# Feed-forward tail: block exponents for the hidden-layer quantiser, with the rounding constant moved from VectorE to ScalarE

A Trainium2 kernel in raw Bass, reviewed for correctness before it was run.

## The reference

~~~python
import numpy as np
import jax
import jax.numpy as jnp
def _softmax(x, axis=-1):
    return jax.nn.softmax(x, axis=axis)
def _gelu(x):
    return jax.nn.gelu(x, approximate=True)
def _silu(x):
    return jax.nn.silu(x)
def _sigmoid(x):
    return jax.nn.sigmoid(x)
def _layernorm(x, axis=-1, eps=1e-05):
    m = jnp.mean(x, axis=axis, keepdims=True)
    v = jnp.var(x, axis=axis, keepdims=True)
    return (x - m) / jnp.sqrt(v + eps)
def _scatter_add(tgt, idx, src, axis=0):
    return tgt.at[idx].add(src)
def _segment_sum(src, seg, n):
    return jax.ops.segment_sum(src, seg, n)
kernel_name = 'mk_xattn_ffn_d1_seqx_r4_0b0915'
def setup_inputs(seed: int=0):
    np.random.seed(seed)
    _w = jnp.asarray
    def _rec_inputs():
        import jax
        import jax.numpy as jnp
        _rk = jax.random.key(seed)
        x = -0.0002928 + 1 * jax.random.normal(jax.random.fold_in(_rk, 1), (16, 128, 256), jnp.float32)
        _lenS = 128 - jax.random.randint(jax.random.fold_in(_rk, 7), (16,), 0, max(1, 128 // 4) + 1, jnp.int32)
        _lenS2 = 128 - jax.random.randint(jax.random.fold_in(_rk, 8), (16,), 0, max(1, 128 // 4) + 1, jnp.int32)
        _ctx_1024P = jax.random.normal(jax.random.fold_in(_rk, 11), (16, 16, 256), jnp.float32)
        _ctx_1024c = jax.random.dirichlet(jax.random.fold_in(_rk, 511), 0.3 * jnp.ones((16,), jnp.float32), (16, 128))
        _ctx_1024t = jnp.einsum('bsk,bkd->bsd', _ctx_1024c, _ctx_1024P)
        _ctx_1024t = _ctx_1024t * jax.lax.rsqrt(jnp.mean(jnp.square(_ctx_1024t)) + 1e-12) * 0.953939
        ctx_1024 = -1.39393e-06 + 0.999914 * (_ctx_1024t + 0.3 * jax.random.normal(jax.random.fold_in(_rk, 611), (16, 128, 256), jnp.float32))
        return (x, ctx_1024)
    x, ctx_1024 = _rec_inputs()
    def _L0_xattn_setup():
        import jax, jax.numpy as jnp
        import numpy as np
        N_HEADS = 16
        EMBED = 256
        HEAD_DIM = EMBED // N_HEADS
        key = jax.random.key(seed)
        ks = jax.random.split(key, 11)
        B, S, E = (2, 512, EMBED)
        s = 1.0 / np.sqrt(E)
        return {'q': jax.random.normal(ks[0], (B, S, E), jnp.float32), 'k': jax.random.normal(ks[1], (B, S, E), jnp.float32), 'v': jax.random.normal(ks[2], (B, S, E), jnp.float32), 'Wq': jax.random.normal(ks[3], (E, E), jnp.float32) * s, 'bq': jax.random.normal(ks[4], (E,), jnp.float32) * s, 'Wk': jax.random.normal(ks[5], (E, E), jnp.float32) * s, 'bk': jax.random.normal(ks[6], (E,), jnp.float32) * s, 'Wv': jax.random.normal(ks[7], (E, E), jnp.float32) * s, 'bv': jax.random.normal(ks[8], (E,), jnp.float32) * s, 'Wp': jax.random.normal(ks[9], (E, E), jnp.float32) * s, 'bp': jax.random.normal(ks[10], (E,), jnp.float32) * s}
    _L0_xattn_all = _L0_xattn_setup()
    _L0_xattn_in = {k: v for k, v in _L0_xattn_all.items() if k in ('Wq', 'bq', 'Wk', 'bk', 'Wv', 'bv', 'Wp', 'bp')}
    del _L0_xattn_all
    def _L0_ffn_setup():
        import jax, jax.numpy as jnp
        import numpy as np
        B, S, N_EMBD = (4, 1024, 256)
        HIDDEN = 4 * N_EMBD
        M_BITS_FC = 3
        M_BITS_PROJ = 3
        BLOCK_K = 32
        def block_quant(v, m_bits, bk):
            *lead, K = v.shape
            vb = v.reshape(*lead, K // bk, bk)
            amax = jnp.max(jnp.abs(vb), axis=-1, keepdims=True)
            tiny = jnp.asarray(2.0 ** (-126), v.dtype)
            e = jnp.floor(jnp.log2(jnp.maximum(amax, tiny)))
            scale = jnp.exp2(e - m_bits)
            q = jnp.round(vb / scale) * scale
            q = vb + jax.lax.stop_gradient(q - vb)
            return q.reshape(v.shape)
        def lowprec_linear(x, w, b, m_bits, bk):
            xq = block_quant(x, m_bits, bk)
            wq = block_quant(w, m_bits, bk)
            return jnp.einsum('bsk,nk->bsn', xq, wq) + b
        key = jax.random.key(seed)
        k0, k1, k2 = jax.random.split(key, 3)
        x = jax.random.normal(k0, (B, S, N_EMBD), jnp.float32)
        w_fc = jax.random.normal(k1, (HIDDEN, N_EMBD), jnp.float32) * (1.0 / np.sqrt(N_EMBD))
        b_fc = jnp.zeros((HIDDEN,), jnp.float32)
        w_proj = jax.random.normal(k2, (N_EMBD, HIDDEN), jnp.float32) * (1.0 / np.sqrt(HIDDEN))
        b_proj = jnp.zeros((N_EMBD,), jnp.float32)
        return {'x': x, 'w_fc': w_fc, 'b_fc': b_fc, 'w_proj': w_proj, 'b_proj': b_proj}
    _L0_ffn_all = _L0_ffn_setup()
    _L0_ffn_in = {k: v for k, v in _L0_ffn_all.items() if k in ('w_fc', 'b_fc', 'w_proj', 'b_proj')}
    del _L0_ffn_all
    return {'x': x, 'ctx_1024': ctx_1024, 'L0_xattn_Wq': _L0_xattn_in['Wq'], 'L0_xattn_bq': _L0_xattn_in['bq'], 'L0_xattn_Wk': _L0_xattn_in['Wk'], 'L0_xattn_bk': _L0_xattn_in['bk'], 'L0_xattn_Wv': _L0_xattn_in['Wv'], 'L0_xattn_bv': _L0_xattn_in['bv'], 'L0_xattn_Wp': _L0_xattn_in['Wp'], 'L0_xattn_bp': _L0_xattn_in['bp'], 'L0_ffn_w_fc': _L0_ffn_in['w_fc'], 'L0_ffn_b_fc': _L0_ffn_in['b_fc'], 'L0_ffn_w_proj': _L0_ffn_in['w_proj'], 'L0_ffn_b_proj': _L0_ffn_in['b_proj']}
def reference(x, ctx_1024, L0_xattn_Wq, L0_xattn_bq, L0_xattn_Wk, L0_xattn_bk, L0_xattn_Wv, L0_xattn_bv, L0_xattn_Wp, L0_xattn_bp, L0_ffn_w_fc, L0_ffn_b_fc, L0_ffn_w_proj, L0_ffn_b_proj):
    import jax
    import jax.numpy as jnp
    def _L0_xattn_ref(q, k, v, Wq, bq, Wk, bk, Wv, bv, Wp, bp):
        import jax, jax.numpy as jnp
        import numpy as np
        N_HEADS = 16
        EMBED = 256
        HEAD_DIM = EMBED // N_HEADS
        B, Sq, E = q.shape
        Skv = k.shape[1]
        qh = q @ Wq.T + bq
        kh = k @ Wk.T + bk
        vh = v @ Wv.T + bv
        qh = qh.reshape(B, N_HEADS, Sq, HEAD_DIM)
        kh = kh.reshape(B, N_HEADS, Skv, HEAD_DIM)
        vh = vh.reshape(B, N_HEADS, Skv, HEAD_DIM)
        scale = 1.0 / jnp.sqrt(jnp.float32(HEAD_DIM))
        scores = jnp.einsum('bhqd,bhkd->bhqk', qh, kh) * scale
        causal = jnp.triu(jnp.ones((Sq, Sq), bool), k=1)
        scores = jnp.where(causal, -jnp.inf, scores)
        attn = jax.nn.softmax(scores, axis=-1)
        out = jnp.einsum('bhqk,bhkd->bhqd', attn, vh)
        out = out.reshape(B, Sq, E)
        return out @ Wp.T + bp
    def _L0_ffn_ref(x, w_fc, b_fc, w_proj, b_proj):
        import jax, jax.numpy as jnp
        import numpy as np
        B, S, N_EMBD = (4, 1024, 256)
        HIDDEN = 4 * N_EMBD
        M_BITS_FC = 3
        M_BITS_PROJ = 3
        BLOCK_K = 32
        def block_quant(v, m_bits, bk):
            *lead, K = v.shape
            vb = v.reshape(*lead, K // bk, bk)
            amax = jnp.max(jnp.abs(vb), axis=-1, keepdims=True)
            tiny = jnp.asarray(2.0 ** (-126), v.dtype)
            e = jnp.floor(jnp.log2(jnp.maximum(amax, tiny)))
            scale = jnp.exp2(e - m_bits)
            q = jnp.round(vb / scale) * scale
            q = vb + jax.lax.stop_gradient(q - vb)
            return q.reshape(v.shape)
        def lowprec_linear(x, w, b, m_bits, bk):
            xq = block_quant(x, m_bits, bk)
            wq = block_quant(w, m_bits, bk)
            return jnp.einsum('bsk,nk->bsn', xq, wq) + b
        h = lowprec_linear(x, w_fc, b_fc, M_BITS_FC, BLOCK_K)
        h = jax.nn.gelu(h, approximate=False)
        return lowprec_linear(h, w_proj, b_proj, M_BITS_PROJ, BLOCK_K)
    x = x + _L0_xattn_ref(_layernorm(x, axis=-1), ctx_1024, ctx_1024, L0_xattn_Wq, L0_xattn_bq, L0_xattn_Wk, L0_xattn_bk, L0_xattn_Wv, L0_xattn_bv, L0_xattn_Wp, L0_xattn_bp)
    x = x + _L0_ffn_ref(_layernorm(x, axis=-1), L0_ffn_w_fc, L0_ffn_b_fc, L0_ffn_w_proj, L0_ffn_b_proj)
    return x
_drawn_inputs = setup_inputs
def setup_inputs(seed=0):
    import zlib
    import numpy as np
    out = dict(_drawn_inputs(seed))
    spreads = {'L0_ffn_b_fc': (0.0, 0.1), 'L0_ffn_b_proj': (0.0, 0.1)}
    factors = {}
    for name, (base, spread) in spreads.items():
        noise = np.random.default_rng([zlib.crc32(name.encode()), seed]).standard_normal(out[name].shape)
        drawn = base * np.exp(spread * noise) if base else spread * noise
        out[name] = jnp.asarray(drawn.astype(out[name].dtype))
    for name, factor in factors.items():
        out[name] = (out[name] * factor).astype(out[name].dtype)
    return out
~~~

## The kernel before

This version passed the check below.

Parts that the change does not touch are left out, as marked.

~~~python
from contextlib import ExitStack
import concourse.bass as bass
from concourse import mybir
B, S, E = 16, 128, 256
NH, HD = 16, 16
HID, BLK, MBITS = 1024, 32, 3
P = 128
RPH = S // NH
NJ = E // HD
NPAIR = B // 2
PT = 2 * S
KC = E // P
EPS = 1e-5
BIG = 1e30
SCALE = HD ** -0.5
TINY = 2.0 ** -126
MAGIC = 1.5 * 2.0 ** (23 - MBITS)
NG, NM = 4, 4
NW = 4
def build_program(nc, x, ctx, Wq, bq, Wk, bk, Wv, bv, Wp, bp, w_fc, b_fc, w_proj, b_proj, out):
    f32, bf16, i32 = mybir.dt.float32, mybir.dt.bfloat16, mybir.dt.int32
    ALU, ACT, AX = mybir.AluOpType, mybir.ActivationFunctionType, mybir.AxisListType
    x_v = x.rearrange("b s e -> s b e")
    ctx_v = ctx.rearrange("b s e -> s b e")
    out_v = out.rearrange("b s e -> s b e")
    es = ExitStack()
    with es:
        def sb(name, shape, dt=f32):
            return es.enter_context(nc.sbuf_tensor(name, shape, dt))
        def sem(name):
            return es.enter_context(nc.semaphore(name))
        ident_f = sb("ident_f", [P, P])
        ident_b = sb("ident_b", [P, P], bf16)
        ones_b = sb("ones_b", [65, P], bf16)
        mask_q = sb("mask_q", [P, 2, P], bf16)
        col_i = sb("col_i", [P, P], i32)
        col_f = sb("col_f", [P, P])
        colt_i = sb("colt_i", [P, P], i32)
        colt_f = sb("colt_f", [P, P])
        row_i = sb("row_i", [P, 1], i32)
        row_lo = sb("row_lo", [P, 1], i32)
        row_hi = sb("row_hi", [P, 1], i32)
        row_f = sb("row_f", [P, 1])
        rlo_f = sb("rlo_f", [P, 1])
# ... lines 45 to 52 left out
        BP, BF, BO, BN = 0, E, E + HID, 2 * E + HID
# ... lines 54 to 56 left out
        bpart = sb("bpart", [65, BN], bf16)
        fc_rows = sb("fc_rows", [P, HID // P, E])
        pj_rows = sb("pj_rows", [P, KC, HID])
        fc_q = sb("fc_q", [P, HID // P, E], bf16)
        pj_q = sb("pj_q", [P, KC, HID], bf16)
        wfcT = sb("wfcT", [P, KC, HID], bf16)
        wpjT = sb("wpjT", [P, HID // P, E], bf16)
        w_amax = sb("w_amax", [P, HID * KC // BLK // 4])
        w_exp = sb("w_exp", [P, HID * KC // BLK // 4])
        w_mag = [sb(f"w_mag{n}", [P, HID * KC // BLK]) for n in range(2)]
        X = sb("X", [P, B, E])
        XQ = sb("XQ", [P, B, E], bf16)
# ... lines 69 to 77 left out
        QS = [sb(f"QS{n}", [P, NJ // KC * P]) for n in range(2)]
        KS = [sb(f"KS{n}", [P, NJ // KC * P]) for n in range(2)]
        QC = [sb(f"QC{n}", [P, 2 * NM, P]) for n in range(2)]
        VS = [sb(f"VS{n}", [P, NJ // KC * P // 2]) for n in range(2)]
# ... lines 82 to 87 left out
        probT = sb("probT", [P, 4, 2, 2, P])
        oT = sb("oT", [P, NJ, 2, 4, RPH])
        oden = [sb(f"oden{n}", [P, NG, KC, 2, P // NG]) for n in range(2)]
        lden = sb("lden", [P, KC * 2 * P])
        rden = sb("rden", [P, KC * 2 * P])
        den1 = sb("den1", [P, 2 * PT // NG // NM])
        rden1 = sb("rden1", [P, 2 * PT // NG // NM])
        off1 = lden
        off2 = sb("off2", [P, KC * 2 * P])
        nout = sb("nout", [P, KC * 2 * P])
        onrm = sb("onrm", [P, KC, 2, P])
        st2 = sb("st2", [P, 2, 6])
        mv2 = sb("mv2", [P, 2, 2])
        ve2 = sb("ve2", [P, 2])
        rs2 = sb("rs2", [P, 2])
        xn2 = sb("xn2", [P, 2, E])
        xr2 = sb("xr2", [P, 2, E])
        x_amax = sb("x_amax", [P, 2 * E // BLK])
        x_exp = sb("x_exp", [P, 2 * E // BLK])
        x_mag = sb("x_mag", [P, 2 * E // BLK])
        xqT = [sb(f"xqT{n}", [P, KC, P], bf16) for n in range(2)]
        hrn = [sb(f"hrn{n}", [P, HID]) for n in range(2)]
        hq = [sb(f"hq{n}", [P, HID], bf16) for n in range(2)]
        h_amax = sb("h_amax", [P, HID // BLK])
        h_exp = sb("h_exp", [P, HID // BLK])
        h_mag = [sb(f"h_mag{n}", [P, HID // BLK]) for n in range(2)]
        hqT = [sb(f"hqT{n}", [P, HID // P, P], bf16) for n in range(2)]
        res = [m[:, 0:E] for m in full[0:2]]
        s_banks = es.enter_context(nc.psum_tensor("s_banks", [P, NG, 512], f32))
        bank = [s_banks[:, n, :] for n in range(NG)]
        bank += [es.enter_context(nc.psum_tensor(f"bank{n}", [P, 512], f32)) for n in range(4, 8)]
        t_bank, work0, work1, out_b = bank[4:8]
        down_b, exp_b = bank[6], bank[7]
        names = """x0_in x1_in x_in c0_in c1_in wq_in wk_in wv_in wp_in bias_in brow_in fc_in pj_in
            iota v1_set qs_set warm perm_set row_cast col_cast row_bits wT_in wT_out wp_permuted b_parts b_moved ones_set
            bpart_set bn1 ag1 eps1 pow1 xn_ready tx_done tx_copied tc_done tc_copied
            proj_done proj_copied q_stacked k_stacked v_stacked q_apart bias_scaled
            s_done max_done exp_done pt_done pt_copied av_done v_done v_copied
            o_copied o_moved den_moved rden_out rden_moved lden_done rden_done newton onrm_done y_done y_copied
            bn2 ag2 eps2 pow2 xn2_done amax2 exp2 mag2 round2 xq_done
            w_amax_done w_exp_done w_mag_done w_round fc_ready wtr_done wtr_copied
            tq_done tq_copied f1_done gelu_done h_amax_done h_exp_done h_mag_done h_round hq_done
            th_done th_copied f2_done f2_copied res_done last_res stored0 stored1""".split()
        sm = {n: sem(n) for n in names}
        def quant_exp(eng, dst, src):
            return eng.tensor_scalar(dst.bitcast(i32), src.bitcast(i32), 0x7F800000, None, ALU.bitwise_and)
        def quant_mag(eng, dst, src):
            return eng.tensor_scalar(dst, src, TINY, MAGIC, ALU.max, ALU.mult)
        LAST_OUT = 5
        def hid_b(par):
            return s_banks[:, 2 * par:2 * par + 2, :]
        def apart():
            nc.vector.memset(tick[:, :], 0.0)
        def blocks(ap):
            return ap.rearrange("p (k b) -> p k b", b=BLK)
        def spread(ap, n):
            return ap.unsqueeze(2).to_broadcast([P, n, BLK])
        def v_heads(m):
            return slice(m, m + NM * (P - 1) + 1, NM)
        def y_bank(p):
            return out_b if p == NPAIR - 1 else work1 if p > NPAIR - 4 else work0
        def c_bank(p):
            return out_b if p == 0 else work1
        def x_bank(p):
            return t_bank if p == 0 else work1
        def proj_bank(p, t):
            return work0 if p else (work0, work1, out_b)[t]
        def half_bank(n):
            return bank[5 - n]
        def weight_bank(n):
            return work1 if n == 1 else work0
        def q_bank(t):
            return work0[:, t * P:(t + 1) * P] if t < 2 else t_bank[:, 0:P]
        def pt_bank(k):
            return t_bank
        block = es.enter_context(nc.Block())
        scratch = nc.dram_tensor("rden_scratch", (NG * 8 * P,), f32, kind="Internal").ap()
        def steps(eng, step):
            for i in range(NPAIR):
                step(i, i % 2, i == 0, i == NPAIR - 1)
        def ahead(i):
            return type(i) is not int or i < NPAIR - 2
        def tiles(eng, tile):
            for t in range(B):
                tile(t, t % 2, t == 0, t == B - 1)
        @block.sync
        def _(sp):
            for t, (W, arrived) in enumerate(((Wk, sm["wk_in"]), (Wq, sm["wq_in"]), (Wv, sm["wv_in"]))):
                for c in range(KC):
                    sp.dma_start(w_rows[:, t, c, :],
                                 W.rearrange("(j c d) e -> c d j e", c=KC, d=HD)[c]).then_inc(arrived, 16)
            with nc.allow_non_contiguous_dma(reason="biases, one element per partition"):
                for t, bb in enumerate((bk, bq, bv)):
                    for c in range(KC):
                        sp.dma_start(bias[:, t, c:c + 1],
                                     bb.rearrange("(j c d o) -> c d j o", c=KC, d=HD, o=1)[c]).then_inc(sm["bias_in"], 16)
            sp.dma_start(wp_rows[:, :, :], Wp.rearrange("(a p) e -> p a e", p=P)).then_inc(sm["wp_in"], 16)
            for bb, at, w in ((bp, BP, E), (b_fc, BF, HID), (b_proj, BO, E)):
                sp.dma_start(b_rows[at // P:(at + w) // P, :], bb.rearrange("(r n) -> r n", n=P)).then_inc(sm["brow_in"], 16)
            def stack_rows(p, par, t):
# ... lines 188 to 212 left out
            def move_out(p):
                sp.wait_ge(sm["o_copied"], 2 * p + 2)
                if p:
                    sp.wait_ge(sm["onrm_done"], p)
# ... lines 217 to 222 left out
            def move_last():
                sp.wait_ge(sm["o_copied"], 2 * NPAIR)
                sp.wait_ge(sm["onrm_done"], NPAIR - 1)
                for g in range(NG):
# ... lines 227 to 272 left out
        def _(act):
# ... lines 274 to 333 left out
            copy_tc(1)
            def exps(k):
                act.wait_ge(sm["max_done"], k + 1)
                if k >= 4:
# ... lines 338 to 344 left out
            def invert(p):
# ... lines 346 to 350 left out
                act.wait_ge(sm["lden_done"], p + 1)
                nc.scalar.activation(rden[:, :], lden[:, :], ACT.Exp, scale=-1.0).then_inc(sm["rden_done"], 1)
            def copy_tq(t, par):
                act.wait_ge(sm["tq_done"], t + 1)
# ... lines 355 to 360 left out
            def copy_weights(n):
                act.wait_ge(sm["wtr_done"], n + 1)
                dst = wfcT if n < 2 else wpjT
                d = dst[:, :, :].rearrange("p a e -> p (a e)")[:, (n % 2) * HID:(n % 2 + 1) * HID]
                nc.scalar.copy(d, weight_bank(n)[:, :].bitcast(bf16)).then_inc(sm["wtr_copied"], 1)
            def copy_out(i, b):
# ... lines 367 to 369 left out
                nc.scalar.copy(oT[:, :, b, :, :],
                               out_b[:, :].rearrange("p (k j r) -> p j k r", j=NJ, r=RPH))\
                    .then_inc(sm["o_copied"], 1)
            def step(i, par, first, last):
                k = 2 * NW * i
                exps(k)
                exps(k + 1)
                if not last:
                    copy_tx(i + 1)
                    copy_proj(i + 1, 0)
                else:
                    copy_weights(0)
                    copy_weights(1)
                if not first:
                    copy_out(i - 1, 1)
                exps(k + 2)
                exps(k + 3)
                copy_v(i, par)
                if not last:
                    copy_proj(i + 1, 1)
                else:
                    copy_weights(2)
                exps(k + 4)
                exps(k + 5)
                if not last:
                    copy_proj(i + 1, 2)
                else:
                    copy_weights(3)
                    invert(i - 1)
                exps(k + 6)
                exps(k + 7)
                copy_out(i, 0)
                if ahead(i):
                    copy_tc(i + 2)
                if not first and not last:
                    invert(i - 1)
                if last:
                    copy_tq(0, 0)
                    copy_tq(1, 1)
            steps(act, step)
            nc.scalar.preload_act_table_set("gelu_and_others")
            def gelu(t, par):
                for n in range(2):
                    act.wait_ge(sm["f1_done"], 2 * t + n + 1)
                    nc.scalar.activation(bank[2 * par + n][:, :], bank[2 * par + n][:, :],
                                         ACT.Gelu).then_inc(sm["gelu_done"], 1)
            gelu(0, 0)
            copy_out(NPAIR - 1, 1)
            def copy_th(t, par):
                act.wait_ge(sm["th_done"], t + 1)
                if t >= 2:
                    act.wait_ge(sm["f2_done"], t - 1)
                nc.scalar.copy(hqT[par][:, :, :].rearrange("p a t -> p (a t)"),
                               bank[5][:, :].bitcast(bf16)).then_inc(sm["th_copied"], 1)
            def tile(t, par, first, last):
                if not last:
                    gelu(t + 1, 1 - par)
                if t < B - 2:
                    copy_tq(t + 2, par)
                if t >= 2:
                    copy_rows(t - 2, par)
                if not first:
                    copy_th(t - 1, 1 - par)
            def copy_rows(t, par):
                act.wait_ge(sm["f2_done"], t + 1)
                if t >= 2:
                    act.wait_ge(sm[f"stored{par}"], 8 * (t - par))
                nc.scalar.copy(res[par], down_b[:, 0:E]).then_inc(sm["f2_copied"], 1)
            tiles(act, tile)
            for n in range(2):
                act.wait_ge(sm["th_done"], B + n)
                if n == 0:
                    act.wait_ge(sm["f2_done"], B - 2)
                nc.scalar.copy(hqT[1][:, 4 * n:4 * n + 4, :].rearrange("p a t -> p (a t)"),
                               half_bank(n)[:, 0:2 * P].bitcast(bf16)).then_inc(sm["th_copied"], 1)
        @block.gpsimd
        def _(pool):
            nc.gpsimd.iota(col_i[:, :], pattern=[[1, P]], base=0, channel_multiplier=0).then_inc(sm["iota"], 1)
            nc.gpsimd.iota(colt_i[:, :], pattern=[[1, NJ], [NJ, RPH]], base=0, channel_multiplier=0).then_inc(sm["iota"], 1)
            nc.gpsimd.iota(row_i[:, :], pattern=[[0, 1]], base=0, channel_multiplier=1).then_inc(sm["iota"], 1)
            nc.gpsimd.memset(neg_half[:, :], -0.5).then_inc(sm["ones_set"], 1)
            nc.gpsimd.memset(ones_b[:, :], 1.0).then_inc(sm["ones_set"], 1)
            def power1(p):
                pool.wait_ge(sm["eps1"], p + 1)
                nc.gpsimd.tensor_tensor(rs1[:, :], ve1[:, :], neg_half[:, :], ALU.pow).then_inc(sm["pow1"], 1)
            def power2(p):
                pool.wait_ge(sm["eps2"], p + 1)
                nc.gpsimd.tensor_tensor(rs2[:, :], ve2[:, :], neg_half[:, :], ALU.pow).then_inc(sm["pow2"], 1)
            def round_rows(p):
                pool.wait_ge(sm["round2"], p + 1)
                nc.gpsimd.tensor_tensor(XQ[:, bass.ds(2 * p, 2), :].rearrange("p b (k c) -> p (b k) c", c=BLK),
                                        blocks(xr2[:, :, :].rearrange("p b e -> p (b e)")),
                                        spread(x_mag[:, :], 2 * E // BLK), ALU.subtract).then_inc(sm["xq_done"], 1)
            pool.wait_ge(sm["ones_set"], 1)
            power1(0)
            pool.wait_ge(sm["xn_ready"], 2)
            for n in range(2):
                nc.gpsimd.memset(QS[n][:, :], 0.0).then_inc(sm["qs_set"], 1)
# ... lines 468 to 471 left out
            def queries_apart(p, par):
                pool.wait_ge(sm["q_stacked"], 16 * NG * (p + 1))
                if p > 1:
                    pool.wait_ge(sm["s_done"], NW * (p - 1))
                nc.gpsimd.tensor_copy(QC[par][:, :, :].rearrange("p n (j w) -> p n j w", j=NJ // KC),
                                      QS[par][:, :].rearrange("p (j n w) -> p n j w", j=NJ // KC, n=2 * NM))\
# ... lines 478 to 481 left out
            def by_token(ap):
                return ap.rearrange("p (n g t) -> p g n t", g=NG, n=2 * KC)
            def normalise(p):
                pool.wait_ge(sm["rden_done"], p + 1)
                nc.gpsimd.tensor_tensor(by_token(off1[:, :]), by_group[1], by_group[2], ALU.mult)\
                    .then_inc(sm["newton"], 1)
                nc.gpsimd.tensor_tensor(by_token(nout[:, :]), by_group[0], by_group[2], ALU.mult)\
                    .then_inc(sm["newton"], 1)
                pool.wait_ge(sm["newton"], 3 * p + 1)
                nc.gpsimd.tensor_scalar(off2[:, :], off1[:, :], -1.0, 2.0, ALU.mult, ALU.add)\
                    .then_inc(sm["newton"], 1)
                pool.wait_ge(sm["newton"], 3 * p + 3)
                if p:
                    pool.wait_ge(sm["y_done"], p)
                nc.gpsimd.tensor_tensor(onrm[:, :, :, :].rearrange("p c b t -> p (c b t)"), off2[:, :],
                                        nout[:, :], ALU.mult).then_inc(sm["onrm_done"], 1)
            def step(i, par, first, last):
                if i > 1:
# ... lines 500 to 512 left out
                if not last:
                    queries_apart(i + 1, 1 - par)
                else:
                    normalise(i - 1)
                    power2(i - 2)
            def round_weights(u):
                n, q = divmod(u, 4)
                rows, dst = ((fc_rows, fc_q), (pj_rows, pj_q))[n]
                nb = HID * KC // BLK // 4
                some = slice(q * nb * BLK, (q + 1) * nb * BLK)
                flat = blocks(rows[:, :, :].rearrange("p a e -> p (a e)")[:, some])
                mag = spread(w_mag[n][:, q * nb:(q + 1) * nb], nb)
                pool.wait_ge(sm["w_mag_done"], u + 1)
                nc.gpsimd.tensor_tensor(flat, flat, mag, ALU.add).then_inc(sm["w_round"], 1)
                pool.wait_ge(sm["w_round"], u + 1)
                nc.gpsimd.tensor_tensor(blocks(dst[:, :, :].rearrange("p a e -> p (a e)")[:, some]), flat, mag,
                                        ALU.subtract).then_inc(sm["fc_ready"], 1)
            steps(pool, step)
            def tile(t, par, first, last):
                if t == 1:
                    round_rows(NPAIR - 3)
                if t == 3:
                    power2(NPAIR - 2)
                if t == 4:
                    round_rows(NPAIR - 2)
                if t == LAST_OUT + 1:
                    power2(NPAIR - 1)
                if t == LAST_OUT + 3:
                    round_rows(NPAIR - 1)
                parts = 2 if last else 1
                for n in range(parts):
                    pool.wait_ge(sm["h_round"], 2 * t + 2 if not last else 2 * t + 1 + n)
                    if t >= 2:
                        pool.wait_ge(sm["th_done"], t - 1)
                    some = slice(n * HID // parts, (n + 1) * HID // parts)
                    nb = HID // BLK // parts
                    nc.gpsimd.tensor_tensor(blocks(hq[par][:, some]), blocks(hrn[par][:, some]),
                                            spread(h_mag[par][:, n * nb:(n + 1) * nb], nb), ALU.subtract)\
                        .then_inc(sm["hq_done"], 1)
                if t >= 2:
                    add_res(t - 2, par)
            def add_res(t, par):
                pool.wait_ge(sm["f2_copied"], t + 1)
                nc.gpsimd.tensor_tensor(res[par], res[par], X[:, bass.ds(t, 1), :].rearrange("p o e -> p (o e)"),
                                        ALU.add).then_inc(sm["res_done"], 1)
            tiles(pool, tile)
        @block.vector
        def _(dve):
            V = nc.vector
            dve.wait_ge(sm["iota"], 3)
            V.tensor_copy(col_f[:, :], col_i[:, :]).then_inc(sm["col_cast"], 1)
            V.tensor_copy(colt_f[:, :], colt_i[:, :]).then_inc(sm["col_cast"], 1)
            V.tensor_copy(row_f[:, :], row_i[:, :]).then_inc(sm["row_cast"], 1)
            V.tensor_scalar(row_lo[:, :], row_i[:, :], RPH - 1, 4, ALU.bitwise_and,
                            ALU.logical_shift_left).then_inc(sm["row_bits"], 1)
            V.tensor_scalar(row_hi[:, :], row_i[:, :], 3, None, ALU.logical_shift_right).then_inc(sm["row_bits"], 1)
            dve.wait_ge(sm["row_bits"], 2)
            V.tensor_copy(rlo_f[:, :], row_lo[:, :]).then_inc(sm["row_cast"], 1)
            V.tensor_copy(rhi_f[:, :], row_hi[:, :]).then_inc(sm["row_cast"], 1)
            dve.wait_ge(sm["row_cast"], 3)
            V.tensor_tensor(rowt_f[:, :], rlo_f[:, :], rhi_f[:, :], ALU.add).then_inc(sm["row_cast"], 1)
            dve.wait_ge(sm["col_cast"], 2)
            V.tensor_scalar(ident_f[:, :], col_f[:, :], row_f[:, :], None, ALU.is_equal).then_inc(sm["perm_set"], 1)
            def stats1(p):
                if type(p) is int and p == 0:
                    dve.wait_ge(sm["x0_in"], 16)
                elif type(p) is int and p == 1:
                    dve.wait_ge(sm["x1_in"], 16)
                else:
                    dve.wait_ge(sm["x_in"], 16)
                for b in range(2):
# ... lines 584 to 589 left out
                dve.wait_ge(sm["ag1"], 2 * p + 2)
                V.tensor_scalar(ve1[:, :], mv1[:, :, 1], EPS, None, ALU.add).then_inc(sm["eps1"], 1)
            def norm1(p):
                dve.wait_ge(sm["pow1"], p + 1)
                if type(p) is not int or p:
                    dve.wait_ge(sm["tx_done"], p)
                for b in range(2):
                    V.tensor_scalar(xn[:, b, :], X[:, bass.ds(2 * p + b, 1), :].rearrange("p o e -> p (o e)"),
                                    mv1[:, b, 0:1], rs1[:, b:b + 1], ALU.subtract, ALU.mult)\
                        .then_inc(sm["xn_ready"], 1)
            stats1(0)
# ... lines 601 to 603 left out
            for g in range(2):
                V.tensor_scalar(mask_q[:, g, :], colt_f[:, :], rowt_f[:, :], -BIG, ALU.is_gt, ALU.mult)\
                    .then_inc(sm["ones_set"], 1)
            dve.wait_ge(sm["bias_in"], 16 * 6)
            V.tensor_scalar(bias_q[:, :], bias[:, 1, :], SCALE, None, ALU.mult).then_inc(sm["bias_scaled"], 1)
            stats1(1)
            norm1(1)
# ... lines 611 to 622 left out
            dve.wait_ge(sm["wT_in"], 4)
            V.tensor_copy(wpT[:, :, :].rearrange("p c f -> p (c f)"), bank[3][:, :]).then_inc(sm["wT_out"], 1)
            dve.wait_ge(sm["q_stacked"], 16 * NG)
            V.tensor_copy(QC[0][:, :, :].rearrange("p n (j w) -> p n j w", j=NJ // KC),
# ... lines 627 to 641 left out
            def by_token(ap):
                return ap.rearrange("p (n g t) -> p g n t", g=NG, n=2 * KC)
            def invert_last():
                dve.wait_ge(sm["den_moved"], 16 * NG)
                V.reciprocal(rden1[:, :], den1[:, :]).then_inc(sm["newton"], 1)
            def normalise_last():
# ... lines 648 to 650 left out
                V.tensor_tensor(by_token(onrm[:, :, :, :].rearrange("p c b t -> p (c b t)")), by_group[0],
                                by_group[2], ALU.mult).then_inc(sm["onrm_done"], 1)
            def residual(p):
                dve.wait_ge(sm["y_done"], p + 1)
                xp = X[:, bass.ds(2 * p, 2), :].rearrange("p b e -> p (b e)")
                V.tensor_tensor(xp, y_bank(p)[:, :], xp, ALU.add).then_inc(sm["y_copied"], 1)
            def stats2(p):
                dve.wait_ge(sm["y_copied"], p + 1)
# ... lines 659 to 666 left out
                dve.wait_ge(sm["ag2"], 2 * p + 2)
                V.tensor_scalar(ve2[:, :], mv2[:, :, 1], EPS, None, ALU.add).then_inc(sm["eps2"], 1)
            def quantise(p):
                dve.wait_ge(sm["pow2"], p + 1)
                for b in range(2):
                    V.tensor_scalar(xn2[:, b, :], X[:, bass.ds(2 * p + b, 1), :].rearrange("p o e -> p (o e)"),
                                    mv2[:, b, 0:1], rs2[:, b:b + 1], ALU.subtract, ALU.mult)\
                        .then_inc(sm["xn2_done"], 1)
                dve.wait_ge(sm["xn2_done"], 2 * p + 2)
                flat = xn2[:, :, :].rearrange("p b e -> p (b e)")
                V.tensor_reduce(x_amax[:, :], blocks(flat), axis=AX.X, op=ALU.max,
                                apply_absolute_value=True).then_inc(sm["amax2"], 1)
            def quantise_rest(p):
                flat = xn2[:, :, :].rearrange("p b e -> p (b e)")
                dve.wait_ge(sm["amax2"], p + 1)
                quant_exp(V, x_exp[:, :], x_amax[:, :]).then_inc(sm["exp2"], 1)
                dve.wait_ge(sm["exp2"], p + 1)
                if type(p) is not int or p:
                    dve.wait_ge(sm["xq_done"], p)
                quant_mag(V, x_mag[:, :], x_exp[:, :]).then_inc(sm["mag2"], 1)
                dve.wait_ge(sm["mag2"], p + 1)
                V.tensor_tensor(blocks(xr2[:, :, :].rearrange("p b e -> p (b e)")), blocks(flat),
                                spread(x_mag[:, :], 2 * E // BLK), ALU.add).then_inc(sm["round2"], 1)
            def weight_part(u):
                n, q = divmod(u, 4)
                nb = HID * KC // BLK // 4
                rows = (fc_rows, pj_rows)[n][:, :, :].rearrange("p a e -> p (a e)")
                return n, rows[:, q * nb * BLK:(q + 1) * nb * BLK], w_mag[n][:, q * nb:(q + 1) * nb], nb
            def weight_exponents(u):
                n, flat, mag, nb = weight_part(u)
                dve.wait_ge(sm[("fc_in", "pj_in")[n]], 16)
                V.tensor_reduce(w_amax[:, :], blocks(flat), axis=AX.X, op=ALU.max,
                                apply_absolute_value=True).then_inc(sm["w_amax_done"], 1)
                dve.wait_ge(sm["w_amax_done"], u + 1)
                quant_exp(V, w_exp[:, :], w_amax[:, :]).then_inc(sm["w_exp_done"], 1)
                dve.wait_ge(sm["w_exp_done"], u + 1)
                quant_mag(V, mag, w_exp[:, :]).then_inc(sm["w_mag_done"], 1)
            EXPONENTS_AT = {(0, 3): 0, (1, 0): 1, (1, 1): 2, (1, 3): 3, (2, 1): 4, (2, 3): 5, (3, 3): 6, (4, 3): 7}
            def weights_at(i, w):
# ... lines 706 to 732 left out
                    quantise_rest(i - 3)
                if ahead(i):
                    stats1(i + 2)
                weights_at(i, 2)
                if last:
                    residual(i - 2)
                maxes(k + 6)
                copy_pt(k + 4)
                maxes(k + 7)
                copy_pt(k + 5)
                if ahead(i):
                    norm1(i + 2)
                weights_at(i, 3)
                if last:
                    stats2(i - 2)
            steps(dve, step)
            copy_pt(2 * NW * NPAIR - 2)
            quantise(NPAIR - 3)
            copy_pt(2 * NW * NPAIR - 1)
            def tile(t, par, first, last):
                if t == LAST_OUT + 1:
                    residual(NPAIR - 1)
                    stats2(NPAIR - 1)
                dve.wait_ge(sm["gelu_done"], 2 * t + 2)
                V.tensor_reduce(h_amax[:, :].rearrange("p (n k) -> p n k", n=2),
                                hid_b(par).rearrange("p n (k b) -> p n k b", b=BLK), axis=AX.X, op=ALU.max,
                                apply_absolute_value=True).then_inc(sm["h_amax_done"], 1)
                dve.wait_ge(sm["h_amax_done"], t + 1)
                if t == 1:
                    dve.wait_ge(sm["o_copied"], 2 * NPAIR)
                exps = h_exp[:, :] if t in (0, LAST_OUT) else exp_b[:, 0:HID // BLK]
                quant_exp(V, exps, h_amax[:, :]).then_inc(sm["h_exp_done"], 1)
                dve.wait_ge(sm["h_exp_done"], t + 1)
                if t >= 2:
                    dve.wait_ge(sm["hq_done"], t - 1)
                quant_mag(V, h_mag[par][:, :], exps).then_inc(sm["h_mag_done"], 1)
                if t == 0:
                    quantise_rest(NPAIR - 3)
                if t == 2:
                    residual(NPAIR - 2)
                if t in (3, LAST_OUT + 2):
                    quantise(NPAIR - 2 + t // LAST_OUT)
                    quantise_rest(NPAIR - 2 + t // LAST_OUT)
                dve.wait_ge(sm["h_mag_done"], t + 1)
                for n in range(2):
                    V.tensor_tensor(blocks(hrn[par][:, 512 * n:512 * n + 512]), blocks(bank[2 * par + n][:, :]),
                                    spread(h_mag[par][:, 512 // BLK * n:512 // BLK * (n + 1)], 512 // BLK), ALU.add)\
                        .then_inc(sm["h_round"], 1)
                if t == 2:
                    stats2(NPAIR - 2)
                if t == LAST_OUT - 1:
                    normalise_last()
                if t == 1:
                    invert_last()
            tiles(dve, tile)
            for t in range(B - 2, B):
                par = t % 2
                dve.wait_ge(sm["f2_done"], t + 1)
                dve.wait_ge(sm[f"stored{par}"], 8 * (t - par))
                V.tensor_tensor(res[par], down_b[:, 0:E], X[:, bass.ds(t, 1), :].rearrange("p o e -> p (o e)"),
                                ALU.add).then_inc(sm["last_res"], 1)
        @block.tensor
        def _(pe):
            T = nc.tensor
            def by_rows(to, k, b):
                return to[:, k * PT:(k + 1) * PT].rearrange("p (g b w) -> p g b w", g=NG, b=2)[:, :, b]
            def trans_x(p):
                pe.wait_ge(sm["xn_ready"], 2 * p + 2)
                if p:
                    pe.wait_ge(sm["tc_copied"], p + 1)
                for b in range(2):
# ... lines 804 to 816 left out
            def project(p, t):
# ... lines 818 to 821 left out
                if t == 0 and p > 3:
                    pe.wait_ge(sm["y_copied"], p - 3)
                src = xnT if t == 1 else cT
                for c in range(KC):
                    for k in range(KC):
                        ins = T.matmul(proj_bank(p, t)[:, c * PT:(c + 1) * PT], wT[:, t, k, c, :], src[:, k, :],
                                       start=(k == 0), stop=(k == KC - 1))
                ins.then_inc(sm["proj_done"], 1)
            def trans_w(n):
                pe.wait_ge(sm[("wk_in", "wq_in", "wv_in")[n]], 32)
                for k in range(KC):
                    for c in range(KC):
                        ins = T.transpose(bank[n][:, (KC * k + c) * P:(KC * k + c + 1) * P],
                                          w_rows[:, n, c, P * k:P * k + P], ident_f[:, :])
                ins.then_inc(sm["wT_in"], 1)
            pe.wait_ge(sm["ones_set"], 2)
            def keep_busy(to, count):
                for n in range(count):
                    ins = T.matmul(to[:, 0:P], ones_b[:, :], ones_b[:, :], start=True, stop=True)
                ins.then_inc(sm["warm"], 1)
            keep_busy(bank[3], 40)
            pe.wait_ge(sm["perm_set"], 1)
            trans_c(0, 0)
            trans_w(0)
            keep_busy(bank[3], 6)
            trans_w(1)
            trans_x(0)
# ... lines 849 to 855 left out
            for c in range(KC):
                for a in range(KC):
                    ins = T.transpose(bank[3][:, (KC * c + a) * P:(KC * c + a + 1) * P],
                                      wp_perm[:, a, c, :], ident_f[:, :])
            ins.then_inc(sm["wT_in"], 1)
            trans_c(1, 1)
            keep_busy(bank[0], 40)
            def scores(i, w, par):
                if w == 0:
# ... lines 865 to 880 left out
            def transpose_probs(k):
                pe.wait_ge(sm["exp_done"], k + 1)
                if k:
                    pe.wait_ge(sm["pt_copied"], k if pt_bank(k) is t_bank else k - 1)
                for u in range(2):
                    for s in range(2):
# ... lines 887 to 898 left out
            def attend(i, w):
# ... lines 900 to 902 left out
                if w % 2 == 0 and (w or i):
                    pe.wait_ge(sm["o_copied"], 2 * i + w // 2)
                for s in range(2):
                    b, m = divmod(2 * w + s, NM)
# ... lines 907 to 910 left out
            def project_out(p):
# ... lines 912 to 918 left out
                else:
                    pe.wait_ge(sm["o_copied"], 2 * NPAIR)
                for b in range(2):
                    o = y_bank(p)[:, b * E:(b + 1) * E]
# ... lines 923 to 1031 left out
            def trans_h(t, par):
                pe.wait_ge(sm["hq_done"], t + 1)
                if t == 0:
                    pe.wait_ge(sm["tq_copied"], 2)
# ... lines 1036 to 1066 left out
            def half_of_last(n):
                pe.wait_ge(sm["hq_done"], B + n)
                if n == 0:
                    pe.wait_ge(sm["th_copied"], B - 1)
# ... lines 1071 to 1084 left out
_INS = ['x', 'ctx_1024', 'L0_xattn_Wq', 'L0_xattn_bq', 'L0_xattn_Wk', 'L0_xattn_bk', 'L0_xattn_Wv', 'L0_xattn_bv',
        'L0_xattn_Wp', 'L0_xattn_bp', 'L0_ffn_w_fc', 'L0_ffn_b_fc', 'L0_ffn_w_proj', 'L0_ffn_b_proj']
def kernel(**inputs):
# ... lines 1088 to 1093 left out
    for name in _INS:
        a = np.ascontiguousarray(inputs[name])
        arrays[f"in_{name}"] = a
        args.append(nc.dram_tensor(f"in_{name}", a.shape, mb.dt.from_np(a.dtype), kind="ExternalInput").ap())
    args.append(nc.dram_tensor("out_0", (B, S, E), mb.dt.float32, kind="ExternalOutput").ap())
# ... lines 1099 to 1102 left out
~~~

## The change

The change shortens VectorE's chain for each hidden tile. A single bitwise instruction now turns the block maximum into 1.5 times its power of two. A fused `scalar_tensor_tensor` multiplies that by `RAISE` and adds the GELU output, so VectorE no longer waits for a separate magic-number instruction. ScalarE computes the same magic number into `h_mag` alongside, and GpSimd subtracts it later. The maxima take the PSUM scratch in `exp_b`, while the exponents get two SBUF buffers because two engines now read them.

~~~diff
--- before.py
+++ after.py
@@ -14,8 +14,9 @@
 BIG = 1e30
 SCALE = HD ** -0.5
 TINY = 2.0 ** -126
 MAGIC = 1.5 * 2.0 ** (23 - MBITS)
+RAISE = 2.0 ** (23 - MBITS)
 NG, NM = 4, 4
 NW = 4
 def build_program(nc, x, ctx, Wq, bq, Wk, bk, Wv, bv, Wp, bp, w_fc, b_fc, w_proj, b_proj, out):
     f32, bf16, i32 = mybir.dt.float32, mybir.dt.bfloat16, mybir.dt.int32
@@ -108,9 +109,9 @@
         xqT = [sb(f"xqT{n}", [P, KC, P], bf16) for n in range(2)]
         hrn = [sb(f"hrn{n}", [P, HID]) for n in range(2)]
         hq = [sb(f"hq{n}", [P, HID], bf16) for n in range(2)]
         h_amax = sb("h_amax", [P, HID // BLK])
-        h_exp = sb("h_exp", [P, HID // BLK])
+        h_exp = [sb(f"h_exp{n}", [P, HID // BLK]) for n in range(2)]
         h_mag = [sb(f"h_mag{n}", [P, HID // BLK]) for n in range(2)]
         hqT = [sb(f"hqT{n}", [P, HID // P, P], bf16) for n in range(2)]
         res = [m[:, 0:E] for m in full[0:2]]
         s_banks = es.enter_context(nc.psum_tensor("s_banks", [P, NG, 512], f32))
@@ -130,8 +131,11 @@
             th_done th_copied f2_done f2_copied res_done last_res stored0 stored1""".split()
         sm = {n: sem(n) for n in names}
         def quant_exp(eng, dst, src):
             return eng.tensor_scalar(dst.bitcast(i32), src.bitcast(i32), 0x7F800000, None, ALU.bitwise_and)
+        def half_up(eng, dst, src):
+            return eng.tensor_scalar(dst.bitcast(i32), src.bitcast(i32), 0x7F800000, 0x00400000, ALU.bitwise_and,
+                                     ALU.bitwise_or)
         def quant_mag(eng, dst, src):
             return eng.tensor_scalar(dst, src, TINY, MAGIC, ALU.max, ALU.mult)
         LAST_OUT = 5
         def hid_b(par):
@@ -155,8 +159,12 @@
         def half_bank(n):
             return bank[5 - n]
         def weight_bank(n):
             return work1 if n == 1 else work0
+        def h_exps(t):
+            return h_exp[t % 2][:, :]
+        def h_maxima(t):
+            return h_amax[:, :] if t in (0, LAST_OUT) else exp_b[:, 0:HID // BLK]
         def q_bank(t):
             return work0[:, t * P:(t + 1) * P] if t < 2 else t_bank[:, 0:P]
         def pt_bank(k):
             return t_bank
@@ -425,12 +433,18 @@
                 if not last:
                     gelu(t + 1, 1 - par)
                 if t < B - 2:
                     copy_tq(t + 2, par)
+                magic(t, par)
                 if t >= 2:
                     copy_rows(t - 2, par)
                 if not first:
                     copy_th(t - 1, 1 - par)
+            def magic(t, par):
+                act.wait_ge(sm["h_exp_done"], t + 1)
+                if t >= 2:
+                    act.wait_ge(sm["hq_done"], t - 1)
+                nc.scalar.activation(h_mag[par][:, :], h_exps(t), ACT.Copy, scale=RAISE).then_inc(sm["h_mag_done"], 1)
             def copy_rows(t, par):
                 act.wait_ge(sm["f2_done"], t + 1)
                 if t >= 2:
                     act.wait_ge(sm[f"stored{par}"], 8 * (t - par))
@@ -541,8 +555,9 @@
                     round_rows(NPAIR - 1)
                 parts = 2 if last else 1
                 for n in range(parts):
                     pool.wait_ge(sm["h_round"], 2 * t + 2 if not last else 2 * t + 1 + n)
+                    pool.wait_ge(sm["h_mag_done"], t + 1)
                     if t >= 2:
                         pool.wait_ge(sm["th_done"], t - 1)
                     some = slice(n * HID // parts, (n + 1) * HID // parts)
                     nb = HID // BLK // parts
@@ -753,31 +768,30 @@
                 if t == LAST_OUT + 1:
                     residual(NPAIR - 1)
                     stats2(NPAIR - 1)
                 dve.wait_ge(sm["gelu_done"], 2 * t + 2)
-                V.tensor_reduce(h_amax[:, :].rearrange("p (n k) -> p n k", n=2),
+                if t == 1:
+                    dve.wait_ge(sm["o_copied"], 2 * NPAIR)
+                V.tensor_reduce(h_maxima(t).rearrange("p (n k) -> p n k", n=2),
                                 hid_b(par).rearrange("p n (k b) -> p n k b", b=BLK), axis=AX.X, op=ALU.max,
                                 apply_absolute_value=True).then_inc(sm["h_amax_done"], 1)
                 dve.wait_ge(sm["h_amax_done"], t + 1)
-                if t == 1:
-                    dve.wait_ge(sm["o_copied"], 2 * NPAIR)
-                exps = h_exp[:, :] if t in (0, LAST_OUT) else exp_b[:, 0:HID // BLK]
-                quant_exp(V, exps, h_amax[:, :]).then_inc(sm["h_exp_done"], 1)
-                dve.wait_ge(sm["h_exp_done"], t + 1)
+                exps = h_exps(t)
                 if t >= 2:
-                    dve.wait_ge(sm["hq_done"], t - 1)
-                quant_mag(V, h_mag[par][:, :], exps).then_inc(sm["h_mag_done"], 1)
+                    dve.wait_ge(sm["h_mag_done"], t - 1)
+                half_up(V, exps, h_maxima(t)).then_inc(sm["h_exp_done"], 1)
                 if t == 0:
                     quantise_rest(NPAIR - 3)
                 if t == 2:
                     residual(NPAIR - 2)
                 if t in (3, LAST_OUT + 2):
                     quantise(NPAIR - 2 + t // LAST_OUT)
                     quantise_rest(NPAIR - 2 + t // LAST_OUT)
-                dve.wait_ge(sm["h_mag_done"], t + 1)
+                dve.wait_ge(sm["h_exp_done"], t + 1)
                 for n in range(2):
-                    V.tensor_tensor(blocks(hrn[par][:, 512 * n:512 * n + 512]), blocks(bank[2 * par + n][:, :]),
-                                    spread(h_mag[par][:, 512 // BLK * n:512 // BLK * (n + 1)], 512 // BLK), ALU.add)\
+                    V.scalar_tensor_tensor(blocks(hrn[par][:, 512 * n:512 * n + 512]),
+                                           spread(exps[:, 512 // BLK * n:512 // BLK * (n + 1)], 512 // BLK), RAISE,
+                                           blocks(bank[2 * par + n][:, :]), ALU.mult, ALU.add)\
                         .then_inc(sm["h_round"], 1)
                 if t == 2:
                     stats2(NPAIR - 2)
                 if t == LAST_OUT - 1:
~~~

## The check

The check is the build for the chip, then a run in the instruction-level simulator with its race detector on. The run must end, and the outputs must be finite and agree with the reference within bounds. The ways it can end:

A. it passes
B. a data race: two accesses to the same memory (SBUF, PSUM or DRAM) that nothing orders, a PSUM bank conflict among them
C. a semaphore race: a wait that different increments can meet, or an increment or clear that is not ordered with a wait and can change what the wait sees
D. deadlock or hang: instructions wait on each other for ever, whether the build finds the cycle, the simulator stops, or the run times out
E. NaN or inf turns up in an output or on the way
F. wrong values: finite, but they differ from the reference by more than the check allows
G. a read of memory that was never written or still holds another tile's data, or an access out of bounds
H. the build refuses the kernel: no space, an operand or instruction that the hardware rules do not allow, or a check of the builder such as low-precision accumulation
I. the chip stops the program with an error

## The review, before the run

**Numerics.** The old constant was 2^e · 1.5 · 2^20. The new one is `(bits & 0x7F800000) | 0x00400000`, which is 1.5 · 2^e, times `RAISE` = 2^20. Both products are exact, so VectorE and ScalarE agree bit for bit. An all-zero block gives a tiny constant and still rounds to 0. Losing the `TINY` clamp is harmless.

**Operands.** `scalar_tensor_tensor` reads one SBUF input (`exps`) and one PSUM input (`bank[2 * par + n]`), which respects the limit of one PSUM tensor input. Two bitwise ops with integer immediates already occur for `row_lo`. Copy with a scale is an ordinary activation, and the Trainium skill's "ScalarE: Activation LUTs" says copy is in every table set.

**`exp_b` (bank 7).**
- It now holds maxima, and tiles 0 and 5 use SBUF `h_amax`.
- Tile 1 waits for `o_copied` 16 before the reduce.
- Tile 4 reads it before `normalise_last` releases the last projection.
- Tile 6 writes it after `residual` and `stats2`, which waits for `y_copied`. Safe.

**`h_exp[par]`.** ScalarE's `magic(t-2)` reads it and `half_up(t)` rewrites it. `dve.wait_ge(sm["h_mag_done"], t - 1)` is the exact count. Safe against ScalarE's read.

**`h_mag[par]`.** ScalarE writes it after `act.wait_ge(sm["hq_done"], t - 1)`, so GpSimd has finished tile t-2. GpSimd reads it after `pool.wait_ge(sm["h_mag_done"], t + 1)`. Safe, also for the two halves of tile 15.

**Deadlock.** `magic(t)` stands behind `gelu(t + 1)` and `copy_tq(t + 2)`. It needs `half_up(t)`, which needs `gelu(t)` and `magic(t-2)`. A cycle would arise if TensorE ran `trans_h(t)` before tile t+1's first matmuls or tile t+2's transposes, or if the last projection sat behind tile 5's second matmul. The visible ScalarE order suggests neither.

**`hrn[par]`: least trusted.** VectorE writes it at tile t. GpSimd reads it in `blocks(hrn[par][:, some])`. Tile t must therefore wait until GpSimd has finished tile t-2, that is `hq_done` ≥ t-1.

The old code had exactly that wait, placed before `quant_mag`. It guarded `h_mag`, and because the `hrn` writes came later it guarded `hrn` too. The change moves the wait to ScalarE's `magic(t)`. VectorE waits only for `h_mag_done` ≥ t-1, which is `magic(t-2)`. That one waited for `hq_done` ≥ t-3, so it vouches only for GpSimd tile t-4.

Take t = 2, which rewrites `hrn[0]`, last read by GpSimd tile 0:
- `gelu_done` ≥ 6 comes from `gelu(2)`, first in ScalarE's tile 1. Before it stand `gelu(1)`, `copy_tq(2)` and `magic(0)`. None waits for `hq_done` 1; the first `copy_th(0)` comes after `gelu(2)`.
- `h_mag_done` ≥ 1 is `magic(0)`, with no wait on `hq_done`. GpSimd itself needs that event before it may start reading `hrn[0]`.
- `residual(NPAIR - 2)` depends on an earlier projection.

In general, `gelu(t)` follows `copy_th(t-3)`, which vouches for GpSimd tile t-3, one tile short.

The only rescue would be TensorE issuing `trans_h(t-2)` before tile t's first matmuls. That body is left out. ScalarE's order (`gelu(t + 1)`, then `copy_th(t - 1)`) suggests TensorE issues those matmuls first. The other order would also tie them to a GpSimd pass of over 2 µs.

In time the accesses probably stay apart, with roughly a VectorE tile and a reduce between them. Values would then come out right, but a detector that follows semaphores would report an unordered write after read on `hrn0`. `magic(t)`'s own wait does not help, since the tile's `scalar_tensor_tensor` waits only for `h_exp_done`.

Chances: A 26%, B 60%, C 2%, D 6%, E 1%, F 2%, G 1%, H 2%, I 0%.

Forecast: B.

## The result

The version failed with a data race.

~~~text
RaceCondition: Single-core race (core 0)
WRITE(hrn1) without proper synchronization with prior op READ(hrn1) which is Pool instruction #92, but this WRITE is only synchronized with Pool instructions through #91.
Prior Instruction I-1459 :  PL TensorTensor wait:S[th_done]>=2 out=[dt.bfloat16@hq1_set:[[1024, 128], [1, 1024]]] in=[dt.float32@hrn1_set:[[1024, 128], [1, 1024]], dt.float32@h_mag1_set:[[32, 128], [1, 32], [0, 32]]] op=AluOpType.subtract  update:S[hq_done]++1
Current Instruction I-2264 : DVE TensorScalarPtr wait:S[h_exp_done]>=6 out=[dt.float32@hrn1_set:[[1024, 128], [1, 512]]] in=[dt.float32@h_exp1_set:[[32, 128], [1, 16], [0, 32]], 1048576, dt.float32@s_banks_set+1024:[[2048, 128], [1, 512]]] op0=AluOpType.mult reverse0=False op1=AluOpType.add reverse1=False apply_transpose=False is_tensor_scalar_addr=False is_scalar_tensor_tensor=True is_tensor_tensor_scan=False negate_second_output=False  update:S[h_round]++1
~~~

## The repair

A later version passed the same check. Against the failing version:

~~~diff
--- before.py
+++ after.py
@@ -138,38 +138,38 @@
         def quant_mag(eng, dst, src):
             return eng.tensor_scalar(dst, src, TINY, MAGIC, ALU.max, ALU.mult)
         LAST_OUT = 5
         def hid_b(par):
             return s_banks[:, 2 * par:2 * par + 2, :]
         def apart():
             nc.vector.memset(tick[:, :], 0.0)
         def blocks(ap):
             return ap.rearrange("p (k b) -> p k b", b=BLK)
+        def h_exps(t):
+            return h_exp[t % 2][:, :]
+        def h_maxima(t):
+            return h_amax[:, :] if t in (0, LAST_OUT) else exp_b[:, 0:HID // BLK]
         def spread(ap, n):
             return ap.unsqueeze(2).to_broadcast([P, n, BLK])
         def v_heads(m):
             return slice(m, m + NM * (P - 1) + 1, NM)
         def y_bank(p):
             return out_b if p == NPAIR - 1 else work1 if p > NPAIR - 4 else work0
         def c_bank(p):
             return out_b if p == 0 else work1
         def x_bank(p):
             return t_bank if p == 0 else work1
         def proj_bank(p, t):
             return work0 if p else (work0, work1, out_b)[t]
         def half_bank(n):
             return bank[5 - n]
         def weight_bank(n):
             return work1 if n == 1 else work0
-        def h_exps(t):
-            return h_exp[t % 2][:, :]
-        def h_maxima(t):
-            return h_amax[:, :] if t in (0, LAST_OUT) else exp_b[:, 0:HID // BLK]
         def q_bank(t):
             return work0[:, t * P:(t + 1) * P] if t < 2 else t_bank[:, 0:P]
         def pt_bank(k):
             return t_bank
         block = es.enter_context(nc.Block())
         scratch = nc.dram_tensor("rden_scratch", (NG * 8 * P,), f32, kind="Internal").ap()
         def steps(eng, step):
             for i in range(NPAIR):
                 step(i, i % 2, i == 0, i == NPAIR - 1)
@@ -781,18 +781,20 @@
                 half_up(V, exps, h_maxima(t)).then_inc(sm["h_exp_done"], 1)
                 if t == 0:
                     quantise_rest(NPAIR - 3)
                 if t == 2:
                     residual(NPAIR - 2)
                 if t in (3, LAST_OUT + 2):
                     quantise(NPAIR - 2 + t // LAST_OUT)
                     quantise_rest(NPAIR - 2 + t // LAST_OUT)
                 dve.wait_ge(sm["h_exp_done"], t + 1)
+                if t >= 2:
+                    dve.wait_ge(sm["hq_done"], t - 1)
                 for n in range(2):
                     V.scalar_tensor_tensor(blocks(hrn[par][:, 512 * n:512 * n + 512]),
                                            spread(exps[:, 512 // BLK * n:512 // BLK * (n + 1)], 512 // BLK), RAISE,
                                            blocks(bank[2 * par + n][:, :]), ALU.mult, ALU.add)\
                         .then_inc(sm["h_round"], 1)
                 if t == 2:
                     stats2(NPAIR - 2)
                 if t == LAST_OUT - 1:
                     normalise_last()
~~~

## Which parts matter

Each of these was run through the same check:

- only the part of the repair at lines 147 to 147 (from `def spread(ap, n):`) of the failing version: failed with a data race, as before
- only the part of the repair at lines 790 to 790 (from `for n in range(2):`) of the failing version: passed the check

## Why

**The fault.** `hrn[par]` has two buffers. VectorE writes `hrn[par]` in tile t, and GpSimd reads it in the subtract `blocks(hrn[par][:, some])`. VectorE's tile t must therefore wait for GpSimd's subtract of tile t-2.

Before the change, VectorE had that wait. `dve.wait_ge(sm["hq_done"], t - 1)` stood before `quant_mag`. Its direct purpose was `h_mag[par]`, but it also protected `hrn[par]`, because the `hrn` writes come later on the same engine. The change moved the `h_mag` write to ScalarE, and the wait moved with it into `magic`. In its place VectorE got `dve.wait_ge(sm["h_mag_done"], t - 1)`, before `half_up`.

**The trips in the message.**
- The VectorE write waits for `h_exp_done` ≥ 6, so t + 1 = 6 and t = 5. It writes 512 columns of `hrn1` and reads `s_banks` from offset 1024, which is bank 2 and so n = 0.
- The Pool read waits for `th_done` ≥ 2, so t - 1 = 2 and t = 3. It reads all 1024 columns of `hrn1`.

**What VectorE's tile 5 knows about GpSimd.**
- `h_mag_done` ≥ 4 is `magic(3)`, which waited for `hq_done` ≥ 2. That covers subtracts 0 and 1.
- `gelu_done` ≥ 12 is `gelu(5)` in ScalarE's tile 4. The last `copy_th` before it is `copy_th(2)`, and `trans_h` starts with `pe.wait_ge(sm["hq_done"], t + 1)`. That covers subtract 2.
- `quantise(6)` in VectorE's tile 3 waited for `pow2` ≥ 7. That is `power2(6)`, which GpSimd issues in its tile 3 directly before the subtract.

The subtract of tile 3 is the next Pool operation. This fits "only synchronized with Pool instructions through #91" against #92. Identifying #91 as `power2(6)` is an inference from code order.

**Why tile 5 was reported.** The `pow2` wait at tile 3 happens to order tiles 3 and 4 as well: `power2(6)` follows GpSimd's subtracts 1 and 2. Tile 2 needs subtract 0. No visible line supplies that order, but `residual(NPAIR - 2)` waits for `y_done` before the write, and the TensorE lines behind that projection are left out. Why tile 2 was not reported is not settled. Tile 8 looks like tile 5 by the visible lines: `power2(7)` comes directly before subtract 6. The message names one race only, so whether others existed is not shown.

**The repair.** The lines that matter are these, added directly before the `hrn` writes:

`if t >= 2:`
`dve.wait_ge(sm["hq_done"], t - 1)`

At t = 5 this waits for `hq_done` ≥ 4, so subtracts 0 to 3 have completed. `hq_done` rises once per tile up to tile 14, so the count is exact on every trip, including t = 15. The run with only this part passed. It is a real cure, because the overwrite now waits for the read to finish.

The wait also stands after `half_up`, `residual` and `quantise`, so VectorE can do that work first. The wait inside `magic` is separate: it protects `h_mag`, which ScalarE writes.

Moving `h_exps` and `h_maxima` above `spread` has nothing to do with the fault. The run with only that part failed with the same kind of race.

## On a chip

It could do harm: if GpSimd were late, VectorE would overwrite `hrn` while the older tile was still being subtracted, and `hq` would hold finite wrong values. This rests on the code and on the Trainium skill's "Trainium Architecture — The Big Picture", which says engines run in parallel and synchronise only through semaphores. Nothing shown says whether chip timing would make the two accesses meet.

## The review in hindsight

The review named the right buffer, cause and letter. The step that decided it was asking what the moved wait had covered besides `h_mag`: "It guarded `h_mag`, and because the `hrn` writes came later it guarded `hrn` too." Its general count, that `gelu(t)` vouches only for GpSimd tile t-3, is what holds at the reported trip.

There is a gap in the worked example. It took t = 2, expected a report on `hrn0`, and set aside one possible ordering with "`residual(NPAIR - 2)` depends on an earlier projection", without noting that the lines that decide what `y_done` carries are left out. The tool reported `hrn1`, at t = 5.

The review also listed TensorE's order as "The only rescue", and so missed a partial one in visible code. `quantise(6)` in VectorE's tile 3 waits for `pow2`, and GpSimd issues `power2(6)` in its own tile 3. That orders tiles 3 and 4 and stops exactly one instruction short of what tile 5 needs. Listing every VectorE wait on something GpSimd signals would have led to tile 5 as a trip that no visible line covers.

## What to carry to other kernels

When a change moves a wait to another engine along with the write it guarded, list every later write on the old engine that the wait also covered. For each reused buffer, count whether the remaining waits reach the reader's exact trip; a wait on the same reader at an earlier trip is not enough. Count more than one trip, because waits placed at special trips can hide the gap on some of them, as `pow2` did here for tiles 3 and 4.
